# A change to a kernel

A Trainium2 kernel in raw Bass. Each change is traced through the code before it is run; then its result is given, and at the end why.

## The inputs

From the reference program:

~~~python
kernel_name = 'mk_flamingo_gated_d4_seqx_r8_b2ec23'
~~~

The reference program's inputs, by name, type and shape:

~~~text
x: float32 [16, 56, 256]
ctx_512: float32 [16, 1500, 64]
g_xattn: float32 [4]
g_ffn: float32 [4]
L0_xattn_Wq: float32 [256, 256]
L0_xattn_Wkv_expand: float32 [512, 64]
L0_xattn_Wout: float32 [256, 256]
L0_ffn_gate_w: float32 [64, 256]
L0_ffn_e_bias: float32 [64]
L0_ffn_w1: float32 [64, 128, 256]
L0_ffn_w2: float32 [64, 256, 128]
L0_ffn_shared_up_w: float32 [512, 256]
L0_ffn_shared_down_w: float32 [256, 512]
L1_xattn_Wq: float32 [2048, 256]
L1_xattn_w_kc_q: float32 [16, 128, 192]
L1_xattn_w_kc_kv: float32 [16, 128, 64]
L1_xattn_W_qr: float32 [16, 192, 64]
L1_xattn_W_kr: float32 [16, 64, 64]
L1_xattn_Wo: float32 [256, 2048]
L1_ffn_w_gate: float32 [1024, 256]
L1_ffn_w_up: float32 [1024, 256]
L1_ffn_w_down: float32 [256, 1024]
L1_ffn_ln_weight: float32 [1024]
L2_xattn_Wq: float32 [2048, 256]
L2_xattn_w_kc_q: float32 [16, 128, 192]
L2_xattn_w_kc_kv: float32 [16, 128, 64]
L2_xattn_W_qr: float32 [16, 192, 64]
L2_xattn_W_kr: float32 [16, 64, 64]
L2_xattn_Wo: float32 [256, 2048]
L2_ffn_gate_w: float32 [16, 256]
L2_ffn_w_gate: float32 [16, 176, 256]
L2_ffn_w_up: float32 [16, 176, 256]
L2_ffn_w_down: float32 [16, 256, 176]
L3_xattn_Wq: float32 [2048, 256]
L3_xattn_w_kc_q: float32 [16, 128, 192]
L3_xattn_w_kc_kv: float32 [16, 128, 64]
L3_xattn_W_qr: float32 [16, 192, 64]
L3_xattn_W_kr: float32 [16, 64, 64]
L3_xattn_Wo: float32 [256, 2048]
L3_ffn_rms_weight: float32 [256]
L3_ffn_router_w: float32 [256, 8]
L3_ffn_w_gate: float32 [8, 256, 128]
L3_ffn_w_up: float32 [8, 256, 128]
L3_ffn_w_down: float32 [8, 128, 256]
L3_ffn_sw_gate: float32 [256, 128]
L3_ffn_sw_up: float32 [256, 128]
L3_ffn_sw_down: float32 [128, 256]
~~~

## The kernel

This version passes the check below. Parts that the changes do not touch are left out, as marked.

~~~python
from itertools import count
import numpy as np
import concourse.bass as bass
from concourse import mybir
F32, F32R, BF16 = mybir.dt.float32, mybir.dt.float32r, mybir.dt.bfloat16
ALU = mybir.AluOpType
ACT = mybir.ActivationFunctionType
AX = mybir.AxisListType
P = 128
B, S, D = 16, 56, 256
T = B * S
NT = T // P
KD = D // P
HT = T // 2
L, DC = 1500, 64
NL, LP = 12, 125
H = 16
K1 = 128
DQ, DQH = 192, 96
# ... lines 20 to 22 left out
E3, TOP3 = 8, 2
NB0, NB2, NB3 = E0 + 4, E2 * I2 // P, E3 + 1
# ... lines 25 to 30 stand in the diff
    def __init__(self, nc, name, events, after=None):
        self.sem = after.sem if after else nc.alloc_semaphore(name)
        first = after.last if after else 0
        self.value = {k: first + n + 1 for n, k in enumerate(events)}
        self.last = first + len(self.value)
    def at(self, *event):
        return self.sem, self.value[event]
class Own:
    def __init__(self, nc, name):
        self.sem, self.value = nc.alloc_semaphore(name), 0
    def up(self):
        self.value += 1
        return self.sem, 1
    def now(self):
        return self.sem, self.value
# ... lines 46 to 53 left out
    def sem(self, *load):
        return self.sems[self.slot[load]]
    def at(self, *load):
        return self.sems[self.slot[load]], self.value[load]
class Memory:
    def __init__(self, nc):
        self.nc, self.at, self.end, self.n = nc, (nc.sbuf_base + 31) // 32 * 32, nc.sbuf_usable_end, 0
    def take(self, name, shape, dt):
        size = int(np.prod(shape[1:])) * (2 if dt == BF16 else 4)
        self.n += 1
        t = self.nc.alloc_sbuf_tensor_at(f"{name}_{self.n}", list(shape), dt, offset=self.at)
        self.at += (size + 31) // 32 * 32
        assert self.at <= self.end, (name, self.at, self.end)
        return t
# ... lines 68 to 71 left out
    return np.repeat(np.sin(angle), 2, axis=-1).astype(f), np.repeat(np.cos(angle), 2, axis=-1).astype(f)
def constants():
# ... lines 74 to 80 left out
    c["cos_k"] = cos.reshape(LP, NL * DC)
    c["sin_k"] = signed.reshape(LP, NL * DC)
    sin, cos = rope_tables(S, DQ)
# ... lines 84 to 104 stand in the diff
    c["sel3"] = (rows == np.arange(E3)[None, :]).astype(f)
    return c
# ... lines 107 to 129 left out
    order = [("fetch", n) for n in range(3)] + [("split", 0), ("split", 1)]
# ... lines 131 to 157 left out
def core_order(merged):
    units = [(j, c) for j in range(NT) for c in range(3)]
    makes = [("make", 0, mt, c) for c in range(2) for mt in range(H // 2)] if merged else []
    order = makes[:H // 2]
# ... lines 162 to 170 left out
    for b in range(B):
# ... lines 172 to 176 left out
        for phase, quota in enumerate(((2, 2, 2, 1),) * 3):
# ... lines 178 to 199 left out
            if phase == 2:
                order.append(("add", b, 9))
                if b > 0:
                    order.append(("div", b - 1))
# ... lines 204 to 212 stand in the diff
        for task, behind in (("hidden", 0), ("down", 4), ("turn", 3), ("in", -2), ("apply", 5), ("ynorm", 6), ("rms", 1),
                             ("quant", 2)):
            if 0 <= k - behind < NT and not (task == "in" and k + 2 < 2):
                order.append((task, k - behind))
        for _ in range(2):
# ... lines 218 to 224 left out
CORES, CORE0 = {n: core_order(n != 2) for n in (1, 2, 3)}, core0_order()
FFN = {0: expert_order(NB0, NB0 - E0, 8, context_order() + fold_order(1, 2), False),
# ... lines 227 to 229 left out
FFN1 = FFN1_FOLD[0] + bit_order(FFN1_FOLD[1:])
# ... lines 231 to 243 left out
        elif t[0] in ("fu", "fm", "fg", "fa", "cturn", "in", "ynorm"):
# ... lines 245 to 257 left out
def build(nc, io, out, steps=8):
    mem = Memory(nc)
    psum = nc.alloc_psum_tensor("psum", [P, 8, 512], F32)
    X = mem.take("X", [P, NT, D], F32)
# ... lines 262 to 264 left out
    ident = mem.take("ident", [P, P], F32)
    ones = mem.take("ones", [P, P], F32)
# ... lines 267 to 272 left out
    norm_at = mem.at
    Y = mem.take("Y", [P, NT, D], F32)
    norm_end = mem.at
# ... lines 276 to 285 left out
    def at(where):
        mem.at = where
# ... lines 288 to 294 left out
    assert mem.at <= w1_at
    at(base)
    Wo0 = mem.take("WoT", [16, H, D], F32)
# ... lines 298 to 303 stand in the diff
    K1t = [mem.take("K1", [P, L], F32R) for _ in range(3)]
    after_k1 = mem.at
# ... lines 306 to 313 left out
    turned = [mem.take("turned", [DQH, 2, HT], F32) for _ in range(4)]
    at(folded_at)
    Q1 = [mem.take("Q1", [P, T], F32R) for _ in range(2)]
    Q2 = [mem.take("Q2", [P, T], F32R) for _ in range(2)]
# ... lines 318 to 321 left out
    bd = mem.take("bd", [NT, T], F32)
    K2t = [mem.take("K2", [P, L], F32R) for _ in range(2)]
    NE = 8
    E = [mem.take("E", [P, T], F32) for _ in range(NE - 1)]
    RS = mem.take("RS", [P, HT], F32)
    mx = mem.take("mx", [P, 2, NT * 3], F32)
    nm = mem.take("nm", [P, 2, NT], F32)
    at(norm_at)
    SA = [mem.take("SA", [P, T], F32) for _ in range(2)]
    assert mem.at <= norm_end
    at(folded_at + 3 * 4 * T)
    E.append(mem.take("E", [P, T], F32))
    assert mem.at <= base
# ... lines 335 to 367 stand in the diff
    assert mem.at <= w1_at
    at(w1_at)
# ... lines 370 to 380 left out
        for _ in range(FOLD_BUFS[layer]):
# ... lines 382 to 399 left out
    for f in (0, 2, 3):
# ... lines 401 to 407 left out
        rows, wide = (P, E0) if f == 0 else (64, E2 * I2 if f == 2 else E3)
# ... lines 409 to 445 left out
        if f == 0:
            cos, sin = mem.take("cos_k", [P, NL * DC], F32), mem.take("sin_k", [P, NL * DC], F32)
            raw = [mem.take("ctx_raw", [P, NL, DC], F32) for _ in range(2)]
# ... lines 449 to 454 left out
    def done(order, *kinds):
        return [t[1:] for t in order if t[0] in kinds]
    tiles = range(NT)
    rounds = [(r, i) for r in range(8) for i in tiles]
    turns = [(r, i) for r in (0, 1, 2, 4, 5, 6, 8) for i in tiles]
    layers = (1, 2, 3)
# ... lines 461 to 464 left out
    once = [()]
    def per_core(*kinds):
        return [(n, *t[1:]) for n, t in cores if t[0] in kinds]
    def per_ffn(*kinds):
        return [(f, *t[1:]) for f, t in f_order if t[0] in kinds]
    def flag(name, events, after=None):
        return Flag(nc, name, events, after)
    met = count(1)
    meet = flag("stage_met", [])
    act_own, dve_own, pool_own = (Own(nc, n) for n in ("act_own", "dve_own", "pool_own"))
# ... lines 475 to 478 left out
    fg_made, g_set = flag("fg_made", done(folds, "fg")), flag("g_set", done(folds, "fg"))
    fm_made, mh_set, ml_set = (flag(n, fm0 + done(folds, "fm")) for n in ("fm_made", "mh_set", "ml_set"))
    fa_made, ah_set, al_set = (flag(n, fm0 + done(folds, "fa")) for n in ("fa_made", "ah_set", "al_set"))
    q_tiles = [(0, mt, c) for mt in range(H // 2) for c in range(2)]
# ... lines 483 to 507 stand in the diff
    valued = flag("", per_core("values"), valued0)
    o_divided = flag("o_divided", per_core("div"))
    out_tiles = [(n, i) for n in range(4) for i in tiles]
# ... lines 511 to 523 left out
    squared = flag("squared", [u for u in per_ffn("gate") if not SWIGLU[u[0]]])
    hh_set, hl_set, downed = (flag(n, per_ffn("gate")) for n in ("hh_set", "hl_set", "downed"))
# ... lines 526 to 547 stand in the diff
    bq_turn, terms_set, turned_set = (flag("", turn_units, x) for x in (gate_made, rms_in, rms_out))
    uq_made, uq_set = (flag("", [(i,) for i in range(H)], x) for x in (up_made, sg_set))
    sq_set, ms_set, rms_set = flag("", once, ss_set), flag("", once, c_set), flag("", once, turned_set)
    z_set = flag("", [(i,) for i in tiles], xq_set)
    def one(name, per=1, loads=((),), after=None):
        return Landed(nc, name, 1, [(0, x) for x in loads], per, after)
    ident_in, x_in, g_in = one("ident"), one("x"), one("vectors", 2)
    fold0_m, fold0_a = one("tables_a", 2), one("tables_b", 2)
    fold_loads = [(n, p) for n in layers for p in range(H // 2)]
    ring = lambda name, per, loads: Landed(nc, name, 2, [(p % FOLD_BUFS[n], (n, p)) for n, p in loads], per)
    fold_r, fold_m = ring("fold_r", 1, fold_loads), ring("fold_m", 2, fold_loads)
    fold_a = ring("fold_a", 2, [x for x in fold_loads if x[0] != 2])
# ... lines 560 to 572 stand in the diff
    ws_in = Landed(nc, "ws", 4, [(n % 4, (f, n)) for f, n in per_ffn("fetch")])
    x_stored = one("out")
    def upper_free(f, use):
        kind, key = use[0], use[1:]
# ... lines 577 to 586 left out
    for f, order in ((0, FFN[0]), (1, FFN1), (2, FFN[2]), (3, FFN[3])):
        uses = upper_uses(order, f)
        for m, use in enumerate(uses):
# ... lines 590 to 605 left out
    def tok(i):
        return slice(i * P, (i + 1) * P)
    half = [slice(c * HT, (c + 1) * HT) for c in range(2)]
# ... lines 609 to 616 left out
    def sp_fold(e, n, p):
        src = lambda name: io[f"a{n}_{name}"][:, 2 * p:2 * p + 2]
# ... lines 619 to 631 left out
        e.dma_start(buf["wv"][:, :, :], src("Wv")).then_inc(fold_m.sem(n, p), 16)
# ... lines 633 to 636 left out
        e.dma_start(buf["wq"][:, :, :], src("Wq")).then_inc(fold_a.sem(n, p), 16)
        e.dma_start(buf["wc"][:, :, :, :], src("WcT")).then_inc(fold_a.sem(n, p), 16)
    def sp_attention(e, n):
        if n > 0:
            sp_keys(e, n, 0)
            if n != 2:
                sp_keys2(e, n, 0)
# ... lines 644 to 657 stand in the diff
            if n == 2:
                sp_keys(e, n, 1)
# ... lines 660 to 665 left out
        if n == 1:
            for k, name in enumerate(("f1_gate", "f1_up", "f1_down")):
                e.dma_start(raws[k][:, :], io[name]).then_inc(wraw_in.sem(k), 16)
# ... lines 669 to 694 left out
                            io["ctx"][b].rearrange("(p j) d -> p (j d)", j=NL)).then_inc(raw_in.sem(b), 16)
# ... lines 696 to 702 left out
    def sp_bits(e):
        e.dma_start(lw[:, :], io["f1_ln"].rearrange("(a n) -> a n", a=1).broadcast_to([P, I1])).then_inc(ln_in.sem(), 16)
        begun = False
        for kind, *t in FFN1:
            if kind == "fload":
                sp_fold(e, *t)
            elif not begun:
                begun = True
                for g in range(4):
                    hs = slice(4 * g, 4 * g + 4)
                    e.dma_start(Wq2[g // 2][:, 4 * (g % 2):4 * (g % 2) + 4, :], io["a2_Wq"][:, hs, :]).then_inc(heads_in.sem(g), 16)
                    e.dma_start(Wc2[:, hs, :], io["a2_Wc"][:, hs, :]).then_inc(heads_in.sem(g), 16)
        stage_end(e, next(met))
    def sync_program(e):
        e.dma_start(ident[:, :], io["ident"]).then_inc(ident_in.sem(), 16)
        e.dma_start(X[:, :, :], io["x"].rearrange("b s d -> (b s) d").rearrange("(i p) d -> p i d", p=P)).then_inc(x_in.sem(), 16)
        e.dma_start(gates[:, 0:4], io["g_xattn"].rearrange("(a n) -> a n", a=1).broadcast_to([P, 4])).then_inc(g_in.sem(), 16)
        e.dma_start(gates[:, 4:8], io["g_ffn"].rearrange("(a n) -> a n", a=1).broadcast_to([P, 4])).then_inc(g_in.sem(), 16)
        e.dma_start(Wo0[:, :, :], io["a0_WoT"]).then_inc(fold0_m.sem(), 16)
# ... lines 722 to 727 stand in the diff
            if n == 1:
# ... lines 729 to 731 left out
        e.dma_start(out.rearrange("b s d -> (b s) d").rearrange("(i p) d -> p i d", p=P), X[:, :, :]).then_inc(x_stored.sem(), 16)
# ... lines 733 to 739 left out
        bank = upper(e, f, kind, n, p)
# ... lines 741 to 796 left out
    def make_queries(e, n, mt, c, bank):
        pairs = []
        for kd in range(KD):
            o = slice(mt * P, (mt + 1) * P)
# ... lines 801 to 812 stand in the diff
                e.wait_ge(*heads_in.at(h // 4))
# ... lines 814 to 819 left out
        def turn(u):
# ... lines 821 to 845 left out
        for u in range(2 * H + 2):
            if u < 2 * H:
                turn(u)
            if u % 4 < 2 and u // 4 * 2 + 2 + u % 4 < H:
# ... lines 850 to 928 stand in the diff
            e.wait_ge(small_free.sem, m - 1)
        return 6 + m % 2
    def pe_core(e, n):
# ... lines 932 to 934 left out
        for kind, b, *t in CORES[n]:
            if kind == "make":
                m = made.index((n, *t))
                if m >= 6:
                    e.wait_ge(*q_set.at(*made[m - 6]))
# ... lines 940 to 1008 left out
    def pe_experts(e, f):
# ... lines 1010 to 1024 left out
        for kind, *t in FFN[f]:
# ... lines 1026 to 1037 left out
            elif kind == "gate" and t[0] >= free:
# ... lines 1039 to 1044 left out
                if f == 0:
                    rows, pick_e = P, m["selr"][:, x:x + 1].broadcast_to([P, P])
                elif f == 2:
                    rows = 32 + E2
                    pick_e = m["selr"][0:rows, x * P:(x + 1) * P]
                else:
                    rows = 32 + E3
# ... lines 1052 to 1104 left out
    def pe_bits(e):
        for kind, *t in FFN1:
# ... lines 1107 to 1130 left out
            elif kind == "down":
                i, = t
                bank = upper(e, 1, kind, i)
                e.wait_ge(*hqt_set.at(i, 1))
                product(e, psum[:, bank, 0:D], [(HQ[:, k, tok(i)], Wd[:, k, :]) for k in range(I1 // P)]).then_inc(down_made.sem, 1)
# ... lines 1136 to 1139 left out
    def tensor_program(e):
# ... lines 1141 to 1143 left out
        for n in range(4):
            if n == 2:
# ... lines 1146 to 1152 stand in the diff
            else:
                pe_core(e, n)
# ... lines 1155 to 1166 left out
        bank = upper_bank[f, (kind, n, p)]
# ... lines 1168 to 1188 left out
    def act_setup(e):
        e.wait_ge(*g_in.at())
        e.activation(tanh_g[:, :], gates[:, :], ACT.Tanh).then_inc(tanh_set.sem, 1)
        for i in tiles:
            act_turn(e, 0, i, 4 + i % 4)
        for p in range(H // 2):
            e.wait_ge(*fm_made.at(0, p))
# ... lines 1196 to 1205 stand in the diff
            if h >= 4:
                q = h - 4
                e.wait_ge(*bq_turn.at(q // 2 * 4 + 2 + q % 2))
            e.activation(BH[h % 4][:, :, :].rearrange("p k q -> p (k q)"), psum[:, 0, 0:KD * DQ], ACT.Copy).then_inc(bh_set.sem, 1)
        head_weights(0)
        head_weights(1)
        for u in range(2 * H + 2):
            if u % 4 < 2 and u // 4 * 2 + 2 + u % 4 < H:
                head_weights(u // 4 * 2 + 2 + u % 4)
            if u >= 2 and u % 2 == 1:
                k = (u - 2) // 2
                e.wait_ge(*uq_made.at(k))
                e.activation(QR[:, k // 2, half[k % 2]], psum[:, 5 + k % 3, 0:HT], ACT.Copy).then_inc(uq_set.sem, 1)
    def query_parts(q1, q2, b, odd, copy, low_at=0):
        cols = slice(odd * HT, (odd + 1) * HT)
# ... lines 1221 to 1256 stand in the diff
        made = [t for t in q_tiles if t[0] == n]
        for kind, b, *t in CORES[n]:
            if kind == "make":
                mt, c = t
                e.wait_ge(*q_made.at(n, mt, c))
                e.activation(QR[:, mt, half[c]], psum[:, made.index((n, mt, c)) % 6, 0:HT], ACT.Copy).then_inc(q_set.sem, 1)
            elif kind == "queries" and t[0] < 4:
                k = t[0]
                if made and b < 2 and k == 0:
                    e.wait_ge(*q_set.at(n, H // 2 - 1, b))
                if k == 0 and b >= 3:
                    e.wait_ge(*scored.at(n, b - 3, NL - 1))
                raw, high, _ = query_parts(Q1n[b % 3], Q2n[b % 2], b, k // 2, k % 2)
# ... lines 1270 to 1364 left out
    def act_bits(e):
        for kind, *t in FFN1:
# ... lines 1367 to 1389 left out
            elif kind == "rms":
                i, = t
                e.wait_ge(*rms_out.at(i))
                e.activation(Hb[:, i, :], Hb[:, i, :], ACT.Copy, scale=rr[:, i:i + 1]).then_inc(rms_scaled.sem, 1)
# ... lines 1394 to 1397 left out
    def scalar_program(e):
# ... lines 1399 to 1401 left out
        for n in range(4):
            if n == 2:
# ... lines 1404 to 1410 stand in the diff
            else:
                act_core(e, n)
# ... lines 1413 to 1423 left out
    def pool_core(e, n):
        g = {k: i for i, k in enumerate(per_core("scores"))}
        sums, lows = [], False
        for kind, b, *t in CORES[n]:
            if kind == "queries" and t[0] >= 4:
                odd = t[0] - 4
# ... lines 1430 to 1437 left out
                raw, high, low = query_parts(Q1n[b % 3], Q2n[b % 2], b, odd, odd, DC)
                e.tensor_tensor(low, raw, high.bitcast(F32), ALU.subtract).then_inc(*(pool_own.up() if odd == 0 else (q2_set.sem, 1)))
                lows = (n, b, 5)
            elif kind == "scores" and t[0] in ADDED:
# ... lines 1442 to 1450 left out
                else:
                    e.wait_ge(*sum_set.at(n, b, ADDED[ADDED.index(k) - 1]))
# ... lines 1453 to 1455 left out
                else:
                    e.wait_ge(*exp_set.at(n, b, k))
                e.tensor_tensor(SA[b % 2][0:LP, :], a[0:LP, :], x[0:LP, :], ALU.add).then_inc(sum_set.sem, 1)
# ... lines 1459 to 1471 stand in the diff
            e.tensor_tensor(CL[i % 3][:, :, :], QR[:, :, tok(i)], CH[i % 3][:, :, :].bitcast(F32), ALU.subtract).then_inc(cl_set.sem, 1)
        parts(0)
# ... lines 1474 to 1521 left out
    def gpsimd_program(e):
# ... lines 1523 to 1527 left out
        for n in range(4):
            if n == 2:
                for u in range(2 * H):
                    e.wait_ge(*terms_set.at(u))
                    if u >= 4:
                        e.wait_ge(*uq_made.at((u - 4) // 2))
# ... lines 1534 to 1540 stand in the diff
            else:
                pool_core(e, n)
# ... lines 1543 to 1550 left out
    def dve_stats(e, r, i):
        e.bn_stats(stats[:, i, :], X[:, i, :]).then_inc(*dve_own.up())
# ... lines 1553 to 1600 left out
                head_weights(u // 4 * 2 + 2 + u % 4)
    def block_diagonal(e, o, src, mask):
# ... lines 1603 to 1673 stand in the diff
        for k in K2t:
# ... lines 1675 to 1679 left out
        e.wait_ge(*bd_in.at(n))
        for kind, b, *t in CORES[n]:
            use = (n, kind, b, *t)
            if use in small_at:
                bank = 6 + small_at[use] % 2
                e.wait_ge(*small_made.at(*use))
# ... lines 1686 to 1688 left out
            elif kind == "max_total":
                e.wait_ge(*small_free.at(n, "max", b, NT - 1, 2))
                e.tensor_reduce(nm[:, b % 2, :], mx[:, b % 2, :].rearrange("p (j c) -> p j c", c=3), AX.X, ALU.max,
                                negate=True).then_inc(nm_set.sem, 1)
# ... lines 1693 to 1717 left out
    def quantise(e, raw, scale, low, high, o, signal=None):
# ... lines 1719 to 1768 left out
    def spread(x, n):
        return x[:, :].unsqueeze(2).broadcast_to([P, NT, n])
    def dve_gates(e, f):
        m = ffn[f]
        n, low = {0: (E0, E0), 2: (E2, 32), 3: (E3, 32)}[f]
# ... lines 1774 to 1806 left out
            e.tensor_scalar(m["low"][:, :, :], gm[:, :, :], 1.0, 1e30, ALU.subtract, ALU.mult).then_inc(*dve_own.up())
# ... lines 1808 to 1969 left out
    def dve_bits(e):
# ... lines 1971 to 1981 left out
        for kind, *t in FFN1:
# ... lines 1983 to 2006 left out
            elif kind == "quant":
                i, = t
                one = slice(i, i + 1)
# ... lines 2010 to 2018 left out
                e.tensor_scalar(cd[:, one], cd[:, one], tanh_g[:, 5:6], None, ALU.mult).then_inc(*dve_own.up())
                e.wait_ge(*dve_own.now())
                quantise(e, Hb[:, i, :], sh[:, one], -128.0, 127.0, Hb[:, i, :], (hq_set.sem, 1))
            elif kind == "fm":
                dve_fold_m(e, *t, upper_bank[1, (kind, *t)])
    def vector_program(e):
        met = count(1)
        dve_setup(e)
        stage_end(e, next(met))
# ... lines 2028 to 2035 stand in the diff
                dve_core(e, n)
# ... lines 2037 to 2050 left out
def layouts(i):
# ... lines 2052 to 2072 left out
    up = np.concatenate([chunks(i["L0_ffn_shared_up_w"]), chunks(i["L0_ffn_w1"].reshape(-1, D))])
# ... lines 2074 to 2081 left out
    rows = lambda w: c(w.reshape(-1, P, w.shape[-1]).transpose(1, 0, 2))
# ... lines 2083 to 2095 left out
def program(nc, arrays, steps=8):
    io = {k: nc.dram_tensor("in_" + k, v.shape, F32, kind="ExternalInput").ap() for k, v in arrays.items()}
# ... lines 2098 to 2107 left out
~~~

## The check

Each version is built for the chip and then run in the instruction-level simulator with its race detector on. The run must end, and the outputs must be finite and agree with the reference within bounds. A version can fail by a data race, a semaphore race, a deadlock, NaN or inf, wrong values, a read of memory that it has not written, or a refusal by the build. The simulator fills memory that was never written with NaN and refuses most reads of bytes that still belong to an earlier tile.

## Change 1, to the kernel above

~~~diff
--- before.py
+++ after.py
@@ -25,6 +25,7 @@
 BIG = 3.0e38
 ROUND = 1.5 * 2.0 ** 23
 CW = L // 3
+QT = 2 * S
 PAIRED = {3: (2, 3), 9: (8, 9)}
 ADDED = (1, 3, 4, 5, 6, 7, 9, 10, 11)
 class Flag:
@@ -84,21 +85,14 @@
     halves = [cos[:, :DQH], sin[:, :DQH], cos[:, DQH:], sin[:, DQH:]]
     c["rope_q"] = np.stack([x.T for x in halves], 1).astype(f)
     late = np.where(np.arange(S)[None, :] > np.arange(S)[:, None], f(-1e30), f(0))
-    s_of_q = (np.arange(NT * P) % S).reshape(NT, P).T
-    c["mask_q"] = late[s_of_q].reshape(P, NT * S).astype(f)
-    c["mask_k"] = np.tile(late.T, (1, H // 2)).astype(f)
+    c["mask_t"] = np.tile(late, (2, 8)).astype(f)
     bd = np.zeros((64, NT, P), f)
     bd[np.arange(NT), np.arange(NT)] = bd[32 + np.arange(NT), np.arange(NT)] = 1
     c["blockdiag"] = bd
     bd = np.zeros((64, NT, P), f)
-    pick = np.zeros((64, P), f)
     for n in range(2 * NT):
         bd[[n, 32 + n], n // 2] = 1
-        pick[[n, 32 + n], n % 2 * DC:(n % 2 + 1) * DC] = 1
-    c["blockdiag2"], c["pick2"] = bd, pick
-    ones = np.zeros((P, P), f)
-    ones[0:S, 0] = ones[DC:DC + S, 1] = 1
-    c["ones2"] = ones
+    c["blockdiag2"] = bd
     c["sel0"] = (np.arange(P)[:, None] % E0 == np.arange(E0)[None, :]).astype(f)
     rows = np.arange(64)[:, None] % 32
     c["sel2"] = (rows == np.arange(E2 * I2)[None, :] // I2).astype(f)
@@ -204,9 +198,12 @@
     order += [("values", B - 1, NL - 1)]
     return order + [("total", B - 1), ("div", B - 1)]
 def core0_order():
-    stages = ("queries", "max", "spread", "scores", "values", "recip", "div")
-    return [(stages[n], step - n) for step in range(B // 2 + len(stages) - 1)
-            for n in reversed(range(len(stages))) if 0 <= step - n < B // 2]
+    order = [("scores", 0), ("scores", 1)]
+    for p in range(B // 2):
+        order += [("turn", p), ("values", p)]
+        if p + 2 < B // 2:
+            order.append(("scores", p + 2))
+    return order
 def bit_order(fold):
     order, fold = [("in", 0), ("in", 1)], list(fold)
     for k in range(NT + 6):
@@ -298,6 +295,7 @@
     Wv0 = mem.take("Wv", [16, H, DC], F32)
     Wq0 = mem.take("Wq", [16, H, D], F32)
     Wk0 = mem.take("Wk", [16, H, DC], F32)
+    fold0_end = mem.at
     at(base)
     QR = mem.take("QR", [P, H // 2, T], F32)
     top = mem.at
@@ -335,33 +333,18 @@
     at(yh_at)
     SB = [mem.take("SB", [P, T], F32) for _ in range(2)]
     at(top)
-    Q10 = [*Q1, *(mem.take("Q1", [P, T], F32R) for _ in range(4))]
-    Q20 = [*Q2, *(mem.take("Q2", [P, T], F32R) for _ in range(4))]
-    bd0 = mem.take("bd", [64, T], F32)
-    RT0 = mem.take("RT", [64, P], F32R)
-    RD0 = mem.take("RD", [64, T], F32R)
-    K10 = mem.take("K1", [P, B // 2, 3, DC], F32R)
-    K20 = mem.take("K2", [P, B // 2, 3, DC], F32R)
-    mkf = mem.take("mask_k", [S, HT], F32)
-    mq = mem.take("mask_q_bf", [P, NT * S], BF16)
-    mk = mem.take("mask_k_bf", [S, HT], BF16)
+    Q0 = mem.take("Q0", [P, B, H // 2, S], F32)
+    EQ = [mem.take("EQ", [QT, 2, 8, DC], F32) for _ in range(3)]
+    ET = [mem.take("ET", [P, T], F32) for _ in range(2)]
+    nm0, sum0, rden0 = ([mem.take(n, [QT, 2, 8], F32) for _ in range(3)] for n in ("nm0", "sum0", "rden0"))
+    V0_at = mem.at
+    V0 = mem.take("V0", [S, B, DC], F32)
+    K0 = mem.take("K0", [P, B, S], F32)
+    V2 = mem.take("V2", [P, B // 2, P], F32)
+    mtf = mem.take("mask_t", [QT, HT], F32)
+    mt0 = mem.take("mask_t_bf", [QT, HT], BF16)
     ident_b = mem.take("ident_bf", [P, P], BF16)
-    ident2 = mem.take("ident2_bf", [S, P], BF16)
-    O10 = [mem.take("O1", [P, T], F32) for _ in range(2)]
-    nm0 = [mem.take("nm", [P, NT], F32) for _ in range(4)]
-    V2 = mem.take("V2", [P, B // 2, P], F32)
-    ones2 = mem.take("ones2", [P, P], F32)
-    pick = mem.take("pick", [64, P], F32)
-    pick_r = mem.take("pick_r", [64, P], F32R)
-    rden2 = mem.take("rden2", [P, 2 * NT], F32)
-    bd2 = mem.take("bd2", [64, T], F32)
-    at(norm_at)
-    E00 = [mem.take("E", [P, T], F32) for _ in range(2)]
-    assert mem.at <= norm_end
-    at(norm_at)
-    V0 = mem.take("V0", [S, B, DC], F32)
-    mqf = mem.take("mask_q", [P, NT * S], F32)
-    assert mem.at <= norm_end
+    assert min(V0_at, mem.at) >= fold0_end
     at(top)
     CH = [mem.take("CH", [P, H // 2, P], F32R) for _ in range(3)]
     CL = [mem.take("CL", [P, H // 2, P], F32R) for _ in range(3)]
@@ -483,25 +466,21 @@
     q_tiles += [(n, *t[2:]) for n in (1, 3) for t in CORES[n] if t[0] == "make"]
     q_made, q_set = flag("q_made", q_tiles), flag("q_set", q_tiles)
     pairs0 = done(CORE0, "scores")
-    both = lambda kind: [(2 * p + k,) for p, in done(CORE0, kind) for k in range(2)]
-    halves = [(p, c) for p, in pairs0 for c in range(2)]
+    halves = [(p, odd) for p, in pairs0 for odd in range(2)]
     constant = flag("constants_set", once)
     tanh_set = flag("tanh_set", once)
-    k0_turned, k0_hi, k0_set = (flag("k0_" + n, [(c,) for c in range(2)]) for n in ("turned", "hi", "set"))
     v2_set = flag("v2_set", once, constant)
-    q10_set, q20_set = (flag(n, both("queries")) for n in ("q1_set", "q2_low_set"))
-    max_made, nm0_set = flag("max_made", both("max")), flag("nm_set", both("max"))
-    spread_made, spread_set = flag("spread_made", both("spread")), flag("spread_set", both("spread"))
-    scored0, exp0_set = flag("scored", halves), flag("exp_set", halves)
-    valued0, o10_set = flag("valued", halves), flag("o_copied", halves)
-    summed0, rden0_set = flag("summed", pairs0), flag("rden_set", pairs0)
-    rden0_turned, rt0_set, rd0_set = (flag(n, pairs0) for n in ("rden_turned", "rt_set", "rd_set"))
-    spread_rden, divided0 = flag("spread_rden", halves), flag("divided", halves)
+    mask0_set = flag("mask0_set", once)
+    k0_turned, k0_low, k0_set = (flag("k0_" + n, [(c,) for c in range(2)]) for n in ("turned", "low", "set"))
+    scored0, sub0_set, exp0_set = flag("scored", pairs0), flag("sub_set", halves), flag("exp_set", halves)
+    rden0_set, norm0_set = flag("rden_set", halves), flag("norm_set", halves)
+    et_made, et_set, valued0 = (flag(n, halves) for n in ("et_made", "et_set", "valued"))
+    out0_low, out0_high = flag("out0_low", halves), flag("out0_high", halves)
     small_uses = [(n, *t) for n, t in cores if t[0] in ("max", "max_spread", "total")]
     small_made, small_free = flag("small_made", small_uses), flag("small_free", small_uses)
-    q1_set = flag("", [e for e in per_core("queries") if e[2] == 3], q10_set)
+    q1_set = flag("", [e for e in per_core("queries") if e[2] == 3], et_set)
     q2_set = flag("q2_set", [e for e in per_core("queries") if e[2] == 5])
-    nm_set = flag("", per_core("max_total"), nm0_set)
+    nm_set = flag("", per_core("max_total"), sub0_set)
     scored, exp_set = flag("", per_core("scores"), scored0), flag("", per_core("scores"), exp0_set)
     pair_set = flag("pair_set", per_core("add"))
     sum_set = flag("sum_set", [e for e in per_core("scores") if e[2] in ADDED])
@@ -526,22 +505,22 @@
     ot_set = flag("ot_set", per_ffn("back"))
     back_groups = [(*k, g) for k in per_ffn("back") for g in range(2)]
     ot_turned, x_back = flag("ot_turned", back_groups), flag("x_back", back_groups)
-    mask_set, pos_made, pos_free = flag("", once, v2_set), flag("", once, k0_turned), flag("", once, k0_set)
-    rot_set, cos_set = flag("", done(FFN[0], "crot"), q20_set), flag("", done(FFN[0], "crot"), spread_set)
+    mask_set, pos_made, pos_free = flag("", once, v2_set), flag("pos_made", once), flag("", once, k0_set)
+    rot_set, cos_set = flag("", done(FFN[0], "crot"), norm0_set), flag("", done(FFN[0], "crot"), mask0_set)
     v_set = flag("", done(FFN[0], "cadd"), rden0_set)
-    v_turned, kh_set, kl_set = (flag("", done(FFN[0], "cturn"), x) for x in (summed0, tanh_set, rt0_set))
+    v_turned, kh_set, kl_set = (flag("", done(FFN[0], "cturn"), x) for x in (et_made, tanh_set, out0_high))
     part_set, part_summed = flag("", once, mask_set), flag("", once, pos_made)
-    x_turned, xq_set, xqt_set = (flag("", done(FFN1, "in"), x) for x in (max_made, pos_free, k0_hi))
+    x_turned, xq_set, xqt_set = (flag("", done(FFN1, "in"), x) for x in (k0_turned, pos_free, k0_low))
     c_set = flag("", once, part_set)
     hidden = done(FFN1, "hidden")
-    gate_made, up_made, sg_set, h_set = (flag("", hidden, x) for x in (spread_made, v_turned, kh_set, cos_set))
+    gate_made, up_made, sg_set, h_set = (flag("", hidden, x) for x in (flag("gate_made", []), v_turned, kh_set, cos_set))
     ss_set = flag("squares_summed", hidden)
     rms_in, rms_out = flag("", done(FFN1, "rms"), v_set), flag("", done(FFN1, "rms"), rot_set)
     rms_scaled, hw_set = flag("rms_scaled", done(FFN1, "rms")), flag("weighted", done(FFN1, "rms"))
     hq_set = flag("", done(FFN1, "quant"), kl_set)
     h_turns = [(i, a) for i, in done(FFN1, "turn") for a in range(2)]
-    h_turned, hqt_set = flag("", h_turns, rden0_turned), flag("hqt_set", h_turns)
-    down_made, x_down = flag("", done(FFN1, "down"), spread_rden), flag("", done(FFN1, "down"), divided0)
+    h_turned, hqt_set = flag("h_turned", h_turns), flag("hqt_set", h_turns)
+    down_made, x_down = flag("down_made", done(FFN1, "down")), flag("x_down", done(FFN1, "down"))
     heads = [(h,) for h in range(H)]
     turn_units = [(u,) for u in range(2 * H)]
     bq_made, bh_set, bl_set = (flag("", heads, x) for x in (x_turned, xqt_set, h_set))
@@ -560,13 +539,13 @@
     k1_in = Landed(nc, "k1_", 3, [(b % 3, (n, b)) for n in layers for b in range(B)])
     raw_in = Landed(nc, "raw", 2, [(b % 2, (b,)) for b in range(B)])
     kt_out = Landed(nc, "kt_out", 2, [(b % 2, (b,)) for b in range(B)])
-    v0_in, masks_in = one("", after=g_in), one("", 5, after=fold0_m)
+    v0_in, masks_in = one("v0"), one("mask_t")
     eb_in, tri_in, rope_k_in = one("", after=v0_in), one("", after=masks_in), one("", 2, after=fold0_a)
     ln_in = one("", after=eb_in)
     rope_q_in = one("", after=ln_in)
     rms_in_w = one("", after=rope_q_in)
     k2_in = Landed(nc, "k2_", 2, [(b % 2, (n, b)) for n in layers for b in range(B)])
-    bd_in = one("bd", 1, [(n,) for n in range(4)])
+    bd_in = one("bd", 1, [(n,) for n in layers])
     wraw_in = Landed(nc, "wraw", 3, [(k, (k,)) for k in range(3)])
     heads_in = Landed(nc, "heads", 4, [(g, (g,)) for g in range(4)], 2)
     gate_in, sel_in = one("gate_w", 1, [(f,) for f in experts]), one("sel", 1, [(f,) for f in experts])
@@ -644,14 +623,9 @@
                 sp_keys(e, n, 1)
         if n == 2:
             e.dma_start(rope[:, :, :], io["rope_q"]).then_inc(rope_q_in.sem(), 16)
-        if n in (0, 2):
+        if n == 2:
             stage_end(e, next(met))
-        if n == 0:
-            e.dma_start(bd0[:, :], io["blockdiag"]).then_inc(bd_in.sem(0), 16)
-            e.dma_start(V0[:, :, :], io["ctx"][:, 0:S, :].rearrange("b l d -> l b d")).then_inc(v0_in.sem(), 16)
-            for tile, name in ((mqf, "mask_q"), (ones2, "ones2"), (bd2, "blockdiag2"), (pick, "pick2"), (mkf, "mask_k")):
-                e.dma_start(tile[:, :], io[name]).then_inc(masks_in.sem(), 16)
-        else:
+        if n > 0:
             if n == 2:
                 sp_keys2(e, n, 0)
             e.dma_start(bd[:, :], io["blockdiag"][0:NT]).then_inc(bd_in.sem(n), 16)
@@ -722,6 +696,8 @@
         e.dma_start(Wv0[:, :, :], io["a0_Wv"]).then_inc(fold0_m.sem(), 16)
         e.dma_start(Wq0[:, :, :], io["a0_Wq"]).then_inc(fold0_a.sem(), 16)
         e.dma_start(Wk0[:, :, :], io["a0_Wk"]).then_inc(fold0_a.sem(), 16)
+        e.dma_start(V0[:, :, :], io["ctx"][:, 0:S, :].rearrange("b l d -> l b d")).then_inc(v0_in.sem(), 16)
+        e.dma_start(mtf[:, :], io["mask_t"]).then_inc(masks_in.sem(), 16)
         stage_end(e, next(met))
         for n in range(4):
             sp_attention(e, n)
@@ -801,12 +777,19 @@
             pairs += split_pairs(AH[:, kd, o], AL[:, kd, o], YH[:, kd, half[c]], YL[:, kd, half[c]])
         product(e, psum[:, bank, 0:HT], pairs).then_inc(q_made.sem, 1)
     def pe_queries(e):
+        e.wait_ge(*v0_in.at())
+        for c in range(2):
+            for b in range(8 * c, 8 * c + 8):
+                t = e.transpose(psum[0:DC, c, (b % 8) * S:(b % 8 + 1) * S], V0[:, b, :], ident[0:S, 0:S])
+            t.then_inc(k0_turned.sem, 1)
         for mt in range(H // 2):
             for c in range(2):
                 m = mt * 2 + c
+                if m in (6, 7):
+                    e.wait_ge(*k0_set.at(m - 6))
                 if m >= 8:
                     e.wait_ge(*q_set.at(0, mt - 4, c))
-                make_queries(e, 0, mt, c, m % 8)
+                make_queries(e, 0, mt, c, (m + 2) % 8)
     def pe_rope_queries(e):
         def head_weights(h):
             if h % 4 == 0:
@@ -850,79 +833,41 @@
                 head_weights(u // 4 * 2 + 2 + u % 4)
             if u >= 2 and u % 2 == 1:
                 to_keys(u - 2)
-    uses0 = []
-    for kind, p in CORE0:
-        uses0 += {"max": [(kind, 2 * p), (kind, 2 * p + 1)], "spread": [(kind, 2 * p), (kind, 2 * p + 1)],
-                  "scores": [(kind, p, 0), (kind, p, 1)], "values": [(kind, p, 0), (kind, p, 1), ("sums", p)],
-                  "recip": [(kind, p)], "div": [(kind, p, 0), (kind, p, 1)]}.get(kind, [])
-    bank0 = {u: (3 + m) % 8 for m, u in enumerate(uses0)}
-    freed0 = {"max": nm0_set, "spread": spread_set, "scores": exp0_set, "values": o10_set, "sums": rden0_set,
-              "recip": rt0_set, "div": divided0}
-    def claim0(e, *use):
-        m = uses0.index(use)
-        if m >= 8:
-            kind, *key = uses0[m - 8]
-            e.wait_ge(*freed0[kind].at(*key))
-        return bank0[use]
-    def keys_of(K, rows, b):
-        return K[0:rows, b // 2, b % 2:b % 2 + 2, :].rearrange("p a n -> p (a n)")
     def pe_core0(e):
-        e.wait_ge(*v0_in.at())
-        for c in range(2):
-            for b in range(8 * c, 8 * c + 8):
-                t = e.transpose(psum[0:DC, c, (b % 8) * S:(b % 8 + 1) * S], V0[:, b, :], ident[0:S, 0:S])
-            t.then_inc(k0_turned.sem, 1)
+        e.wait_ge(*q_set.at(0, H // 2 - 1, 1))
+        e.wait_ge(*v2_set.at())
+        e.wait_ge(*mask0_set.at())
         for kind, p in CORE0:
-            if kind == "max":
-                for b in (2 * p, 2 * p + 1):
-                    bank = claim0(e, "max", b)
-                    if b == 0:
-                        e.wait_ge(*k0_set.at(1))
-                        e.wait_ge(*v2_set.at())
-                    e.wait_ge(*q10_set.at(b))
-                    e.matmul(psum[:, bank, 0:NT * S], ident_b[:, :], mq[:, :], start=True, stop=False, skip_group_check=True)
-                    for j in tiles:
-                        t = e.matmul(psum[:, bank, j * S:(j + 1) * S], Q10[b % 6][:, tok(j)], K10[:, b // 2, b % 2 * 2, 0:S],
-                                     start=False, stop=j == NT - 1, skip_group_check=True)
-                    t.then_inc(max_made.sem, 1)
-            elif kind == "spread":
-                for b in (2 * p, 2 * p + 1):
-                    bank = claim0(e, "spread", b)
-                    e.wait_ge(*nm0_set.at(b))
-                    e.transpose(psum[0:NT, bank, 0:P], nm0[b % 4][:, :], ident[:, :]).then_inc(spread_made.sem, 1)
-            elif kind == "scores":
-                e.wait_ge(*q20_set.at(2 * p + 1))
-                e.wait_ge(*spread_set.at(2 * p + 1))
-                for c in range(2):
-                    bank = claim0(e, "scores", p, c)
-                    e.matmul(psum[0:P, bank, 0:HT], ident2[:, 0:P], mk[:, :], start=True, stop=False, skip_group_check=True)
-                    for b in (2 * p, 2 * p + 1):
-                        e.matmul(psum[:, bank, 0:HT], keys_of(K10, P, b), Q10[b % 6][:, half[c]], start=False, stop=False,
-                                 skip_group_check=True)
-                    for r, b in enumerate((2 * p, 2 * p + 1)):
-                        t = e.matmul(psum[:, bank, 0:HT], keys_of(K20, DC + NT, b), Q20[b % 6][0:DC + NT, half[c]], start=False,
-                                     stop=r == 1, skip_group_check=True)
-                    t.then_inc(scored0.sem, 1)
-            elif kind == "values":
-                e.wait_ge(*exp0_set.at(p, 1))
-                for c in range(2):
-                    bank = claim0(e, "values", p, c)
-                    e.matmul(psum[:, bank, 0:HT], V2[0:P, p, :], E00[p % 2][0:P, half[c]], start=True,
-                             stop=True).then_inc(valued0.sem, 1)
-                bank = claim0(e, "sums", p)
-                for j in tiles:
-                    t = e.matmul(psum[:, bank, 2 * j:2 * j + P], E00[p % 2][0:P, tok(j)], ones2[0:P, :], start=True, stop=True)
-                t.then_inc(summed0.sem, 1)
-            elif kind == "recip":
-                bank = claim0(e, "recip", p)
-                e.wait_ge(*rden0_set.at(p))
-                e.transpose(psum[0:2 * NT, bank, 0:P], rden2[:, :], ident[:, :]).then_inc(rden0_turned.sem, 1)
-            elif kind == "div":
-                e.wait_ge(*rd0_set.at(p))
-                for c in range(2):
-                    bank = claim0(e, "div", p, c)
-                    e.matmul(psum[:, bank, 0:HT], pick_r[0:32 + 2 * NT, :], RD0[0:32 + 2 * NT, half[c]], start=True,
-                             stop=True).then_inc(spread_rden.sem, 1)
+            if kind == "scores":
+                for odd in range(2):
+                    bank = 2 * (p % 2) + odd
+                    if p >= 2:
+                        e.wait_ge(*sub0_set.at(p - 2, odd))
+                    e.matmul(psum[0:QT, bank, 0:HT], ident_b[0:QT, 0:QT], mt0[:, :], start=True, stop=False, skip_group_check=True)
+                for t in range(4):
+                    for k in range(2):
+                        for odd in range(2):
+                            bank, b, o = 2 * (p % 2) + odd, 2 * p + k, (2 * t + k) * S
+                            rows = slice(odd * DC, (odd + 1) * DC)
+                            i = e.matmul(psum[0:QT, bank, o:o + S], Q0[rows, b, 2 * t:2 * t + 2, :].rearrange("p m s -> p (m s)"), K0[rows, b, :],
+                                         start=False, stop=(t, k) == (3, 1), skip_group_check=True)
+                i.then_inc(scored0.sem, 1)
+            elif kind == "turn":
+                for odd in range(2):
+                    e.wait_ge(*norm0_set.at(p, odd))
+                    if p >= 1:
+                        e.wait_ge(*et_set.at(p - 1, odd))
+                    for t in range(4):
+                        i = e.transpose(psum[:, 4 + odd, t * QT:(t + 1) * QT],
+                                        EQ[p % 3][:, odd, 2 * t:2 * t + 2, :].rearrange("p b l -> p (b l)"), ident[0:QT, 0:QT])
+                    i.then_inc(et_made.sem, 1)
+            else:
+                for odd in range(2):
+                    e.wait_ge(*et_set.at(p, odd))
+                    if p >= 1:
+                        e.wait_ge(*out0_low.at(p - 1, odd))
+                        e.wait_ge(*out0_high.at(p - 1, odd))
+                    e.matmul(psum[:, 6 + odd, 0:HT], V2[:, p, :], ET[p % 2][:, half[odd]], start=True, stop=True).then_inc(valued0.sem, 1)
     def small(e, n, *use):
         m = small_at[n, *use]
         if m >= 2:
@@ -1146,7 +1091,7 @@
                 pe_rope_queries(e)
             elif n == 0:
                 pe_queries(e)
-            if n in (0, 2):
+            if n == 2:
                 stage_end(e, next(met))
             if n == 0:
                 pe_core0(e)
@@ -1196,10 +1141,14 @@
             e.activation(MH[:, p, :], psum[:, p % 2, 0:D], ACT.Copy).then_inc(mh_set.sem, 1)
             act_folded(e, 0, p, 2 + p % 2, 0.25)
     def act_queries(e):
+        for c in range(2):
+            e.wait_ge(*k0_turned.at(c))
+            e.activation(K0[0:DC, 8 * c:8 * c + 8, :].rearrange("p b s -> p (b s)"), psum[0:DC, c, 0:HT], ACT.Copy).then_inc(k0_low.sem, 1)
         for mt in range(H // 2):
             for c in range(2):
                 e.wait_ge(*q_made.at(0, mt, c))
-                e.activation(QR[:, mt, half[c]], psum[:, (mt * 2 + c) % 8, 0:HT], ACT.Copy).then_inc(q_set.sem, 1)
+                e.activation(Q0[:, 8 * c:8 * c + 8, mt, :], psum[:, (mt * 2 + c + 2) % 8, 0:HT].rearrange("p (b s) -> p b s", s=S),
+                             ACT.Copy).then_inc(q_set.sem, 1)
     def act_rope_queries(e):
         def head_weights(h):
             e.wait_ge(*bq_made.at(h))
@@ -1221,36 +1170,28 @@
         raw = QR[odd * DC:(odd + 1) * DC, :, b * S:(b + 1) * S]
         high = q1[copy * DC:(copy + 1) * DC, cols].rearrange("p (m s) -> p m s", s=S)
         return raw, high, q2[low_at:low_at + DC, cols].rearrange("p (m s) -> p m s", s=S)
+    def scores_of(p, odd):
+        return EQ[p % 3][:, odd, :, 0:S]
+    def out0(p, odd, k):
+        b = 2 * p + k
+        return (QR[odd * DC:(odd + 1) * DC, :, b * S:(b + 1) * S],
+                psum[k * DC:(k + 1) * DC, 6 + odd, 0:HT].rearrange("p (m s) -> p m s", s=S))
     def act_core0(e):
-        e.wait_ge(*v2_set.at())
-        for c in range(2):
-            n = slice(4 * c, 4 * c + 4)
-            src = psum[0:DC, c, 0:HT].rearrange("p (a r s) -> p a r s", r=2, s=S)
-            e.wait_ge(*k0_turned.at(c))
-            e.activation(K10[0:DC, n, 0:3:2, 0:S], src, ACT.Copy)
-            e.activation(K20[0:DC, n, 0:3:2, 0:S], src, ACT.Copy).then_inc(k0_hi.sem, 1)
         for kind, p in CORE0:
-            if kind == "queries":
-                for b in (2 * p, 2 * p + 1):
-                    if p >= 3:
-                        e.wait_ge(*scored0.at(p - 3, 1))
-                    for odd in range(2):
-                        for copy in range(2):
-                            raw, high, _ = query_parts(Q10[b % 6], Q20[b % 6], b, odd, copy)
-                            i = e.activation(high, raw, ACT.Copy)
-                    i.then_inc(q10_set.sem, 1)
-            elif kind == "scores":
-                for c in range(2):
-                    e.wait_ge(*scored0.at(p, c))
-                    if p >= 2 and c == 0:
-                        e.wait_ge(*summed0.at(p - 2))
-                    e.activation(E00[p % 2][0:P, half[c]], psum[0:P, bank0["scores", p, c], 0:HT], ACT.Exp).then_inc(exp0_set.sem, 1)
-            elif kind == "values":
-                for c in range(2):
-                    e.wait_ge(*valued0.at(p, c))
-                    if p >= 2 and c == 0:
-                        e.wait_ge(*divided0.at(p - 2, 1))
-                    e.activation(O10[p % 2][:, half[c]], psum[:, bank0["values", p, c], 0:HT], ACT.Copy).then_inc(o10_set.sem, 1)
+            if kind == "scores":
+                for odd in range(2):
+                    e.wait_ge(*sub0_set.at(p, odd))
+                    e.activation(scores_of(p, odd), scores_of(p, odd), ACT.Exp).then_inc(exp0_set.sem, 1)
+            elif kind == "turn":
+                for odd in range(2):
+                    e.wait_ge(*et_made.at(p, odd))
+                    if p >= 2:
+                        e.wait_ge(*valued0.at(p - 2, odd))
+                    e.activation(ET[p % 2][:, half[odd]], psum[:, 4 + odd, 0:HT], ACT.Copy).then_inc(et_set.sem, 1)
+            else:
+                for odd in range(2):
+                    e.wait_ge(*valued0.at(p, odd))
+                    e.activation(*out0(p, odd, 0), ACT.Copy).then_inc(out0_low.sem, 1)
     def act_core(e, n):
         g = {k: i for i, k in enumerate(per_core("scores"))}
         ks = list(g)
@@ -1404,7 +1345,7 @@
                 act_rope_queries(e)
             elif n == 0:
                 act_queries(e)
-            if n in (0, 2):
+            if n == 2:
                 stage_end(e, next(met))
             if n == 0:
                 act_core0(e)
@@ -1459,13 +1400,11 @@
                 sums.append((n, b, k))
     def pool_core0(e):
         for kind, p in CORE0:
-            if kind == "queries":
-                for b in (2 * p, 2 * p + 1):
-                    e.wait_ge(*q10_set.at(b))
-                    for odd in range(2):
-                        raw, high, low = query_parts(Q10[b % 6], Q20[b % 6], b, odd, odd)
-                        i = e.tensor_tensor(low, raw, high.bitcast(F32), ALU.subtract)
-                    i.then_inc(q20_set.sem, 1)
+            if kind == "scores":
+                for odd in range(2):
+                    e.wait_ge(*rden0_set.at(p, odd))
+                    e.tensor_tensor(scores_of(p, odd), scores_of(p, odd), rden0[p % 3][:, odd, :].unsqueeze(2).broadcast_to([QT, 8, S]),
+                                    ALU.mult).then_inc(norm0_set.sem, 1)
     def pool_project(e, n):
         def parts(i):
             e.wait_ge(*ch_set.at(n, i))
@@ -1534,7 +1473,7 @@
                     tm, tu = terms[u % 2], turned[u % 4]
                     e.tensor_tensor(tu[:, 0, :], tm[:, 0, :], tm[:, 1, :], ALU.subtract)
                     e.tensor_tensor(tu[:, 1, :], tm[:, 2, :], tm[:, 3, :], ALU.add).then_inc(turned_set.sem, 1)
-            if n in (0, 2):
+            if n == 2:
                 stage_end(e, next(met))
             if n == 0:
                 pool_core0(e)
@@ -1603,71 +1542,45 @@
         rows = o.shape[0]
         return e.tensor_tensor(o.rearrange("p (j q) -> p j q", q=P), src.unsqueeze(1).broadcast_to([rows, NT, P]),
                                mask.rearrange("p (j q) -> p j q", q=P), ALU.mult)
-    def dve_core0(e):
-        e.memset(RT0[:, :].bitcast(F32), 0.0)
-        e.memset(K10[:, :, :, :].bitcast(F32), 0.0)
-        e.memset(K20[:, :, :, :].bitcast(F32), 0.0)
+    def dve_queries(e):
         e.memset(V2[:, :, :], 0.0)
-        e.memset(ident2[:, :], 0.0).then_inc(*dve_own.up())
+        for t in EQ:
+            e.memset(t[:, :, :, :], 0.0)
+        e.tensor_copy(ident_b[:, :], ident[:, :]).then_inc(*dve_own.up())
         e.wait_ge(*dve_own.now())
-        e.memset(K20[DC:DC + NT, :, 0:3:2, 0:S].bitcast(F32), 1.0)
         e.wait_ge(*v0_in.at())
         for k in range(2):
-            e.tensor_copy(V2[k * DC:k * DC + S, :, k * DC:(k + 1) * DC], V0[:, k:B:2, :])
-            e.tensor_copy(ident2[:, k * DC:k * DC + S], ident[0:S, 0:S])
-        e.tensor_copy(ident_b[:, :], ident[:, :])
+            i = e.tensor_copy(V2[k * DC:k * DC + S, :, k * DC:(k + 1) * DC], V0[:, k:B:2, :])
+        i.then_inc(v2_set.sem, 1)
         e.wait_ge(*masks_in.at())
-        e.tensor_copy(pick_r[:, :], pick[:, :])
-        e.tensor_copy(mq[:, :], mqf[:, :])
-        e.tensor_copy(mk[:, :], mkf[:, :]).then_inc(v2_set.sem, 1)
-        e.wait_ge(*bd_in.at(0))
+        e.tensor_copy(mt0[:, :], mtf[:, :]).then_inc(mask0_set.sem, 1)
         for c in range(2):
-            n = slice(4 * c, 4 * c + 4)
-            src = psum[0:DC, c, 0:HT].rearrange("p (a r s) -> p a r s", r=2, s=S)
-            e.wait_ge(*k0_hi.at(c))
-            e.tensor_tensor(K10[DC:P, n, 0:3:2, 0:S], src, K10[0:DC, n, 0:3:2, 0:S].bitcast(F32), ALU.subtract).then_inc(k0_set.sem, 1)
+            e.wait_ge(*k0_low.at(c))
+            e.tensor_copy(K0[DC:P, 8 * c:8 * c + 8, :].rearrange("p b s -> p (b s)"), psum[0:DC, c, 0:HT]).then_inc(k0_set.sem, 1)
+    def dve_core0(e):
+        def spread_q(x):
+            return x.unsqueeze(2).broadcast_to([QT, 8, S])
         for kind, p in CORE0:
-            if kind == "max":
-                for b in (2 * p, 2 * p + 1):
-                    e.wait_ge(*max_made.at(b))
-                    if b >= 4:
-                        e.wait_ge(*spread_made.at(b - 4))
-                    e.tensor_reduce(nm0[b % 4][:, :], psum[:, bank0["max", b], 0:NT * S].rearrange("p (j l) -> p j l", l=S),
-                                    AX.X, ALU.max, negate=True).then_inc(nm0_set.sem, 1)
-            elif kind == "spread":
-                for b in (2 * p, 2 * p + 1):
-                    e.wait_ge(*spread_made.at(b))
+            if kind == "scores":
+                for odd in range(2):
+                    src = psum[0:QT, 2 * (p % 2) + odd, 0:HT].rearrange("p (n l) -> p n l", l=S)
+                    e.wait_ge(*scored0.at(p))
+                    e.tensor_reduce(nm0[p % 3][:, odd, :], src, AX.X, ALU.max, negate=True).then_inc(*dve_own.up())
                     if p >= 3:
-                        e.wait_ge(*scored0.at(p - 3, 1))
-                    block_diagonal(e, Q20[b % 6][DC:DC + NT, :], psum[0:NT, bank0["spread", b], 0:P],
-                                   bd0[0:NT, :]).then_inc(spread_set.sem, 1)
+                        e.wait_ge(*et_made.at(p - 3, odd))
+                    e.wait_ge(*dve_own.now())
+                    e.tensor_tensor(scores_of(p, odd), src, spread_q(nm0[p % 3][:, odd, :]), ALU.add).then_inc(sub0_set.sem, 1)
+                for odd in range(2):
+                    e.wait_ge(*exp0_set.at(p, odd))
+                    e.tensor_reduce(sum0[p % 3][:, odd, :], scores_of(p, odd), AX.X, ALU.add).then_inc(*dve_own.up())
+                    e.wait_ge(*dve_own.now())
+                    if p >= 3:
+                        e.wait_ge(*norm0_set.at(p - 3, odd))
+                    e.reciprocal(rden0[p % 3][:, odd, :], sum0[p % 3][:, odd, :]).then_inc(rden0_set.sem, 1)
             elif kind == "values":
-                e.wait_ge(*summed0.at(p))
-                if p > 0:
-                    e.wait_ge(*rden0_turned.at(p - 1))
-                e.reciprocal(rden2[:, :], psum[:, bank0["sums", p], 0:2 * NT]).then_inc(rden0_set.sem, 1)
-            elif kind == "recip":
-                rows, src = 2 * NT, psum[0:2 * NT, bank0["recip", p], 0:P]
-                e.wait_ge(*rden0_turned.at(p))
-                if p > 0:
-                    e.wait_ge(*rd0_set.at(p - 1))
-                e.tensor_copy(RT0[0:rows, :], src).then_inc(*dve_own.up())
-                e.wait_ge(*dve_own.now())
-                e.tensor_tensor(RT0[32:32 + rows, :], src, RT0[0:rows, :].bitcast(F32), ALU.subtract).then_inc(rt0_set.sem, 1)
-                e.wait_ge(*rt0_set.at(p))
-                if p > 0:
-                    e.wait_ge(*spread_rden.at(p - 1, 1))
-                block_diagonal(e, RD0[0:32 + rows, :], RT0[0:32 + rows, :].bitcast(F32), bd2[0:32 + rows, :]).then_inc(rd0_set.sem, 1)
-            elif kind == "div":
-                for c in range(2):
-                    e.wait_ge(*spread_rden.at(p, c))
-                    e.wait_ge(*o10_set.at(p, c))
-                    for k in range(2):
-                        b, rows = 2 * p + k, slice(k * DC, (k + 1) * DC)
-                        i = e.tensor_tensor(QR[c * DC:(c + 1) * DC, :, b * S:(b + 1) * S],
-                                            O10[p % 2][rows, half[c]].rearrange("p (m s) -> p m s", s=S),
-                                            psum[rows, bank0["div", p, c], 0:HT].rearrange("p (m s) -> p m s", s=S), ALU.mult)
-                    i.then_inc(divided0.sem, 1)
+                for odd in range(2):
+                    e.wait_ge(*valued0.at(p, odd))
+                    e.tensor_copy(*out0(p, odd, 1)).then_inc(out0_high.sem, 1)
     def dve_core(e, n):
         g = {k: i for i, k in enumerate(per_core("scores"))}
         e.memset(Q2n[0][0:DC, :].bitcast(F32), 0.0)
@@ -2028,8 +1941,9 @@
         for n in range(4):
             if n == 2:
                 dve_rope_queries(e)
-            if n in (0, 2):
                 stage_end(e, next(met))
+            elif n == 0:
+                dve_queries(e)
             if n == 0:
                 dve_core0(e)
             else:
~~~

### Trace

**Step 1. Hunks in order.**
- `QT = 2 * S` = 112.
- Constants: `mask_q`, `mask_k`, `pick2`, `ones2` go; `mask_t` [112, 448] comes.
- `core0_order`: scores 0, scores 1, then turn p, values p, scores p+2.
- Memory at `top`: `Q0`, `EQ`x3, `ET`x2, `nm0`/`sum0`/`rden0` x3, `V0`, `K0`, `V2`, masks, `ident_b`; `fold0_end` and an assert.
- Flags: new core-0 flags; several chains rebased; `v0_in`, `masks_in` get their own semaphores; `bd_in` covers layers 1 to 3.
- SP: V0 and mask loads move before the first `stage_end`; the layer-0 `stage_end` goes on all engines.
- PE, ACT, Pool, DVE: query and core-0 bodies rewritten; `dve_queries` added.

**Step 2. Mask and layout constants.** `late` is [56, 56]; `np.tile(late, (2, 8))` is [112, 448]. Row m*56+s and column n*56+l give -1e30 for l > s, for either head row and each of 8 blocks. The score tile has rows (m, s) and columns (2t+k, l), so the mask matches.

**Step 3. Space and overlap with the fold weights.** Wo0, Wv0, Wq0, Wk0 take 16+4+16+4 KiB, so `fold0_end` = base+40960. QR is 8*896*4 = 28672, so `top` = base+28672. From `top`: Q0 28672, EQ 3*4096 to 40960, ET 7168 to 48128, small tiles 9*64 to 48704. `V0_at` is thus base+77376, above `fold0_end`; the assert holds. Then V0 4096, K0 3584, V2 4096, mtf 1792, mt0 896, ident_b 256 end at 63424. The old block from `top` totalled 69216, so the end is lower.

Does Q0 (base+28672 on) hit Wq0 and Wk0 while folds read them? Q0 is first written in `act_queries`, after the kept first `stage_end`. EQ's memset is in `dve_queries`, also after it. V0 and mtf land earlier, but above `fold0_end`. Other setup tiles have left-out addresses.

**Step 4. The removed stage.** Meet numbers: `if n == 2: stage_end(...)` now stands in SP, PE, ACT and Pool, and DVE has it under `if n == 2`. Five engines agree, so no engine waits on a missing meet.

What did the layer-0 stage protect? It kept `Q10` and `Q20`, which reused `Q1` and `Q2` at `folded_at`, off the query operands AH/AL. The new core does not touch `folded_at` or `norm_at`, only QR and the `top` block. The addresses of AH and YH are partly left out; no printed line puts them in that block.

**Step 5. Query stage banks.** Transposes of V0 fill banks 0 and 1 after `v0_in`. `make_queries` uses `(m + 2) % 8`: m=0 bank 2, m=5 bank 7, m=6 bank 0 after `k0_set.at(0)`, m=7 bank 1 after `k0_set.at(1)`, m=8 bank 2 after the q_set of m=0, m=15 bank 1 after m=7. ACT reads `(mt * 2 + c + 2) % 8`, the same bank.

`k0_set` is raised by DVE after `e.wait_ge(*k0_low.at(c))`, so ACT and DVE do not read the bank together and both halves of K0 are written before `k0_set`. DVE reaches it after two DMA waits and local work only; ACT copies both K0 halves before its first `q_made` wait. No cycle.

ACT writes `Q0[:, 8c:8c+8, mt, :]`, [128, 8, 56], from 448 columns ordered (b s): equal shapes.

**Step 6. Scores.** PE first waits for `q_set.at(0, 7, 1)`, `v2_set`, `mask0_set`: Q0, ident_b, V2 and mt0 are covered; K0 by the m=6, 7 waits. For p=0: banks 0, 1; p=1: 2, 3; p=2: 0, 1 after `sub0_set.at(0, odd)`; p=7: 2, 3 after sub0 of p=5. DVE raises sub0 after both the reduce and the add read the bank.

Each score matmul has lhsT [64, 112], rhs [64, 56], output columns (2t+k)*56; the last ends at 448. Could two row tiles write one bank? odd=0 uses rows 0–63 and bank 2(p%2); odd=1 uses rows 64–127 and the next bank. The Trainium skill's PSUM page forbids different row tiles in one bank at once, and these banks differ. The 112-row mask matmul occupies row groups of both and precedes them.

The mask matmul has start=True and writes all 448 columns; later matmuls find the bits set and add. Groups open together lie in different banks.

`scored0` rises once, on the odd=1 final matmul. Does it cover odd=0? The skill's TensorE page says matmuls complete in program order, concurrent tiles included. It covers it.

**Step 7. Softmax on DVE, ACT, Pool.** The reduce gives `nm0` [112, 8], with a `dve_own` wait before the add. The add takes one PSUM and one SBUF input, which is legal. EQ[p%3] at p=3 waits for `et_made.at(0, odd)`, PE's last read of that slot. Exp waits for sub0; the sum waits for exp0; the reciprocal waits for the sum through `dve_own`, and for `norm0_set.at(p - 3)` before overwriting rden0. Pool waits for `rden0_set`, which follows exp and the sum's read. Pool touches only SBUF. nm0 and sum0 reuse at p-3 is behind DVE's own earlier waits.

Columns 56–63 of EQ: are they written before the transpose reads 128 columns? `e.memset(t[:, :, :, :], 0.0)` covers all three slots, DVE waits on the following copy's `dve_own`, and `norm0_set` descends from later DVE work.

**Step 8. Turn and values.** The transpose takes EQ [112, 128] to psum [128, 112], at t*112; four make 448 columns in bank 4+odd, ordered (mt, s). Bank reuse waits for `et_set.at(p - 1, odd)`. ET[p%2] at p=2 waits for `valued0.at(0, odd)`. V2 is block diagonal: rows k*64..+56, columns k*64..+64, zero elsewhere. The output has rows (k, dc), columns (mt, s), which `out0` places in QR[odd*64.., :, b*56..]. Batch 2p+k and head 2mt+odd are right.

Banks 6, 7: values p waits for both out0_low and out0_high of p-1.

ACT reads partitions 0–63 and DVE 64–127 of the same bank, possibly together. Is that a collision? The PSUM page measures different quadrants of one bank as clean; quadrants 0–1 and 2–3 are disjoint. Their QR writes go to different batches.

**Step 9. Deadlock across orders.** PE: S0 S1 T0 V0 S2 T1 V1 S3. T0 needs norm0(0), then Pool, then DVE S0, then PE S0. S2 needs sub0(0). DVE's order is S0, S1, then the copy for V0, then S2; V0 needs et_set(0), which ACT gives after its exp of S1, itself needing only DVE S1. At p=3 DVE waits for et_made(0), already behind V1. Last: T7, V7 need S7, two slots earlier. No wait points forward.

**Step 10. Chained semaphores.** `q1_set` after et_set: ACT to ACT. `nm_set` after sub0: DVE. `rot_set` after norm0: Pool. `cos_set` after mask0 replaces a DVE predecessor with a DVE one, as do `kl_set` after out0_high and `xqt_set` after k0_low on ACT. `v_turned` after et_made: PE, like `summed0`. `gate_made` follows a fresh empty flag; `h_turned`, `down_made`, `x_down` stand alone. `eb_in` follows v0_in; its load is left out, so no finding rests on it.

**Step 11. After core 0.** CH and CL (24576 bytes from `top`) overlay Q0 only. ACT's last core act waits for `valued0.at(7, 1)`, after every score on PE. The guard for DVE's last QR writes is in left-out lines.

**Step 12. Weighing.** No fault is established in printed lines. The riskiest access is writing Q0 and EQ without the layer-0 stage: the kept first `stage_end` retires the fold weights, and `e.wait_ge(*q_set.at(0, H // 2 - 1, 1))` orders the core. The residue is unseen placement of AH/YH. A pass is forecast.

Verdict before the run: it passes the check (chance of passing: 80 in 100).

### Result

The version passed the check. It also gave the right result on a Trainium2 chip.

## Why change 1 passed

A near version failed with a data race:

~~~text
PsumBankConflict: PSUM bank conflict (core 0): DVE READ(psum) and the earlier Activation READ(psum) both use PSUM bank 0, partitions 0-31, and nothing orders them: the earlier instruction is Activation instruction #25 and engine DVE is only synchronized with Activation instructions through #24.
Prior Instruction I-15526 : ACT Activation wait:S[k0_turned]>=1 out=[dt.float32@K0_86_134_set:[[896, 64], [1, 448]]] in=[dt.float32@psum_set:[[4096, 64], [1, 448]], 0, 1, 0] func=ActivationFunctionType.Copy  update:S[k0_low]++1
[cut]
~~~

From that version to this one:

~~~diff
--- before.py
+++ after.py
@@ -787,5 +787,4 @@
                 m = mt * 2 + c
                 if m in (6, 7):
-                    e.wait_ge(*k0_low.at(m - 6))
                     e.wait_ge(*k0_set.at(m - 6))
                 if m >= 8:
@@ -1557,5 +1556,5 @@
         e.tensor_copy(mt0[:, :], mtf[:, :]).then_inc(mask0_set.sem, 1)
         for c in range(2):
-            e.wait_ge(*k0_turned.at(c))
+            e.wait_ge(*k0_low.at(c))
             e.tensor_copy(K0[DC:P, 8 * c:8 * c + 8, :].rearrange("p b s -> p (b s)"), psum[0:DC, c, 0:HT]).then_inc(k0_set.sem, 1)
     def dve_core0(e):
~~~

The easiest place to break was the evacuation of the turned keys. ACT and DVE both read `psum[0:DC, c, 0:HT]`, ACT into `K0[0:DC, ...]` and DVE into `K0[DC:P, ...]`, so they read the same bank and the same partitions.

The line that keeps it right is DVE's `e.wait_ge(*k0_low.at(c))`. ACT raises `k0_low` on the copy that reads the bank, so DVE's read follows its completion.

The near version had `e.wait_ge(*k0_turned.at(c))` there, so both engines could start on PE's increment. The message names the pair: a DVE read against the ACT copy into `K0_86_134_set`, which waits `S[k0_turned]>=1` and updates `S[k0_low]`; bank 0, partitions 0-31, nothing ordering them.

The rule is on the Trainium skill's PSUM page: two engines in one bank and quadrant collide, reads against reads included. The near version on a chip: not run.

The ordering also lets PE drop its `k0_low` wait before m = 6 and 7. DVE's `k0_set` now follows `k0_low`, so `k0_set.at(m - 6)` covers both readers and both halves of `K0`.

The later paired reads in `out0` need no such order: ACT takes partitions 0-63 and DVE 64-127, different quadrants.

The trace in hindsight. The forecast was right. Step 5 decided it: it quotes `e.wait_ge(*k0_low.at(c))` and concludes that ACT and DVE "do not read the bank together", the very pair in the near version's message. Step 12 nevertheless ranks the Q0 and EQ writes as riskiest, a choice the near run does not support. The byte totals recount: 40960 for the fold weights, base+77376 for `V0_at`, 63424 new against 69216 old. Steps 4, 11 and 12 lean on left-out lines, the placement of AH/YH, the guard on DVE's last QR writes and the body of `stage_end`; the simulator pass settles that no fault arises there under its check, and the correct chip output is a separate run.

To carry over. When a change has two engines evacuate the same PSUM bank and partitions, check that the second reader waits on the first reader's completion and not only on the matmul or transpose that filled the bank.
